# A change to a kernel

A Trainium2 kernel in raw Bass. Each change is traced through the code before it is run; then its result is given, and at the end why.

## The inputs

From the reference program:

~~~python
kernel_name = 'mk_xattn_ffn_d1_seqx_r8_1d4a5e'
~~~

The reference program's inputs, by name, type and shape:

~~~text
x: float32 [4, 256, 128]
ctx_768: float32 [4, 512, 96]
L0_xattn_Wq: float32 [128, 1024]
L0_xattn_Wk: float32 [96, 1024]
L0_xattn_Wv: float32 [96, 1024]
L0_xattn_Wo: float32 [1024, 128]
L0_xattn_bo: float32 [128]
L0_ffn_router_w: float32 [8, 128]
L0_ffn_router_b: float32 [8]
L0_ffn_w1: float32 [8, 128, 512]
L0_ffn_b1: float32 [8, 512]
L0_ffn_w2: float32 [8, 512, 128]
L0_ffn_b2: float32 [8, 128]
L0_ffn_gamma: float32 [128]
L0_ffn_beta: float32 [128]
~~~

## The kernel

This version passes the check below. Parts that the changes do not touch are left out, as marked.

~~~python
from contextlib import ExitStack
import concourse.bass as bass
from concourse import mybir
ALU = mybir.AluOpType
ACT = mybir.ActivationFunctionType
F32 = mybir.dt.float32
# ... lines 7 to 18 stand in the diff
    PAIRS = H // 2
    UNITS = B * PAIRS
# ... lines 21 to 28 stand in the diff
    with ExitStack() as ctx:
        def sb(name, shape, dt=F32):
            return ctx.enter_context(nc.sbuf_tensor(name, shape, dt))
        def bank(name):
            return ctx.enter_context(nc.psum_tensor(name, [P, 512], F32))
# ... lines 34 to 41 stand in the diff
        w1_sb = sb("w1_sb", [D, F])
        w2_sb = sb("w2_sb", [P, FC, D])
        b1_sb = sb("b1_sb", [P, FC])
        rows = sb("rows", [P, 4, D])
# ... lines 46 to 54 stand in the diff
        xn = sb("xn", [P, NT, D])
        values = sb("values", [P, KT, INNER])
        probs = sb("probs", [P, 4, NK])
        probsT = sb("probsT", [P, 2, 2, KT, NQ])
        negmax = sb("negmax", [P, 2, 4])
# ... lines 60 to 66 stand in the diff
        ve2, rs2 = sb("ve2", [P, TT]), sb("rs2", [P, TT])
        st3, mv3 = sb("st3", [P, TT, 6]), sb("mv3", [P, TT, 2])
        ve3, rs3 = sb("ve3", [P, TT]), sb("rs3", [P, TT])
        carrier2, carrier3 = sb("carrier2", [P, 1]), sb("carrier3", [P, 1])
        credits = sb("credits", [P, 4])
# ... lines 72 to 80 left out
        out_sb = sb("out_sb", [P, NT, D])
        score_bank = [bank(f"score_bank{i}") for i in range(4)]
        ptr_bank = bank("ptr_bank")
# ... lines 84 to 101 stand in the diff
        ptr_kept = sem("ptr_kept")
        pv_done, attn_kept, wo_done = sem("pv_done"), sem("attn_kept"), sem("wo_done")
        ln2_stats, ln2_aggr, ln2_eps, ln2_rstd = (sem(s) for s in ("ln2_stats", "ln2_aggr", "ln2_eps", "ln2_rstd"))
        t_made, tb2_made = sem("t_made"), sem("tb2_made")
        ffn_done = sem("ffn_done")
        ffn_kept = sem("ffn_kept")
        y_made, ln3_stats, ln3_aggr, ln3_eps, ln3_rstd = (sem(s) for s in ("y_made", "ln3_stats", "ln3_aggr", "ln3_eps", "ln3_rstd"))
        wo_kept = sem("wo_kept")
        x2b_made, yg_made = sem("x2b_made"), sem("yg_made")
        out_made, stored = sem("out_made"), sem("stored")
        tail_hid = sem("tail_hid")
        tail_relu = [sem("tail_relu_act"), sem("tail_relu_dve")]
        def cols(b, n):
            return slice(b * n, b * n + n) if isinstance(b, int) else bass.ds(b * n, n)
        def after(b):
            return nc.s_assert_within(b + 1, 1, B - 1,
                                      skip_runtime_bounds_check_because="used only where b < B - 1")
        def before(b):
            return (b * (B - 1)) // B
        def when(eng, holds, cond, emit):
            if holds:
                emit()
            else:
                with eng.If(cond()):
                    emit()
# ... lines 127 to 157 stand in the diff
            sp.wait_ge(stored, 16 * (B - 1 + TT))
        @block.gpsimd
        def _(pool):
            nc.gpsimd.memset(ident[:, :], 0.0).then_inc(consts_made, 1)
            nc.gpsimd.memset(neghalf[:, :], -0.5).then_inc(consts_made, 1)
            nc.gpsimd.memset(eps[:, :], EPS).then_inc(consts_made, 1)
# ... lines 164 to 184 stand in the diff
                return row.unsqueeze(1).to_broadcast([P, TT, D])
            with pool.Fori(0, B) as b:
                pool.wait_ge(ln2_aggr, b * TT + TT)
                nc.gpsimd.tensor_tensor(ve2[:, :], mv2[:, :, 1], eps[:, 0:TT], ALU.add).then_inc(ln2_eps, 1)
                pool.wait_ge(ln2_eps, b + 1)
                nc.gpsimd.tensor_tensor(rs2[:, :], ve2[:, :], neghalf[:, 0:TT], ALU.pow).then_inc(ln2_rstd, 1)
                nc.gpsimd.tensor_tensor(x2b[:, :, :], x2[:, :, :], per_tile(beta_b), ALU.add).then_inc(x2b_made, 1)
                pool.wait_ge(t_made, b * TT + TT)
                nc.gpsimd.tensor_tensor(tb2[:, :, :], t_sb[:, :, :], per_tile(b2_b), ALU.add).then_inc(tb2_made, 1)
                pool.wait_ge(ln3_aggr, b * TT + TT)
                nc.gpsimd.tensor_tensor(ve3[:, :], mv3[:, :, 1], eps[:, 0:TT], ALU.add).then_inc(ln3_eps, 1)
                pool.wait_ge(ln3_eps, b + 1)
# ... lines 197 to 218 stand in the diff
                nc.scalar.activation(probs[:, i, :], score_bank[i][:, :], ACT.Exp, bias=negmax[:, par, i:i + 1],
                                     accum_out=den[:, par, i:i + 1]).then_inc(exped, 1)
            def keep_transposed(n, par, i):
                h, qt = i // QT, i % QT
# ... lines 223 to 226 left out
            def keep_tT(fb):
                act.wait_ge(ffn_done, fb * 4 + 1)
                nc.scalar.activation(tT[:, :], pv_bank[:, 0:NQ], ACT.Copy).then_inc(ffn_kept, 1)
            def keep_hidden(fb, k):
                act.wait_ge(ffn_done, fb * 4 + 2 + k)
                for j in range(2):
                    c = 2 * k + j
# ... lines 234 to 260 stand in the diff
                    par, nxt = p % 2, (p + 1) % 2
                    n = b * (4 * PAIRS) + 4 * p
# ... lines 263 to 277 stand in the diff
                nc.scalar.activation(hid[:, c, :], score_bank[c][:, 0:NQ], ACT.Relu,
                                     bias=b1_sb[:, c:c + 1]).then_inc(tail_relu[0], 1)
        @block.vector
        def _(dve):
            def stats(st, mv, src, tiles, s_stats, s_aggr, base, carrier=None):
                for k, t in enumerate(tiles):
                    nc.vector.bn_stats(st[:, t, :], src[:, t, :]).then_inc(s_stats, 1)
                for k, t in enumerate(tiles):
                    if isinstance(base, int):
                        dve.wait_ge(s_stats, base + k + 1)
                    elif k == 0:
                        dve.wait_ge(s_stats, base + len(tiles))
                        nc.vector.memset(carrier[:, :], 0.0)
                    nc.vector.bn_aggr(mv[:, t, :], st[:, t, :]).then_inc(s_aggr, 1)
            def apply_norm(dst, src, mv, rs, t, s_made):
                nc.vector.tensor_scalar(dst[:, t, :], src[:, t, :], mv[:, t, 0:1], rs[:, t:t + 1],
# ... lines 294 to 313 stand in the diff
                                        negate=True).then_inc(maxed, 1)
            def row_rden(n, par, i):
                dve.wait_ge(exped, n + 1)
                nc.vector.reciprocal(rden[:, par, i:i + 1], den[:, par, i:i + 1]).then_inc(rden_made, 1)
            def row_norm(n, par, i):
                dve.wait_ge(rden_made, n + 1)
                nc.vector.tensor_scalar(probs[:, i, :], probs[:, i, :], rden[:, par, i:i + 1], None,
                                        ALU.mult).then_inc(normed, 1)
# ... lines 322 to 324 left out
            def residual(fb):
# ... lines 326 to 329 left out
                nc.vector.tensor_tensor(x2[:, :, :], wo_bank[:, 0:NQ].rearrange("p (t d) -> p t d", t=TT), xr,
                                        ALU.add).then_inc(wo_kept, 1)
                dve.wait_ge(wo_kept, fb + 2)
                stats(st2, mv2, x2, range(TT), ln2_stats, ln2_aggr, fb * TT, carrier2)
            def norm2(fb):
# ... lines 335 to 345 stand in the diff
                dve.wait_ge(ln3_rstd, fb + 1)
                for t in range(TT):
                    nc.vector.scalar_tensor_tensor(out=yg[:, t, :], in0=y_sb[:, t, :], scalar=mv3[:, t, 0:1],
                                                   in1=gamma_b, op0=ALU.subtract, op1=ALU.mult).then_inc(yg_made, 1)
                dve.wait_ge(x2b_made, fb + 1)
                for t in range(TT):
                    dve.wait_ge(yg_made, fb * TT + t + 1)
                    o = out_sb[:, fb * TT + t, :] if isinstance(fb, int) else \
                        out_sb[:, bass.ds(fb * TT + t, 1), :].rearrange("p t d -> p (t d)")
                    nc.vector.scalar_tensor_tensor(out=o, in0=yg[:, t, :], scalar=rs3[:, t:t + 1],
                                                   in1=x2b[:, t, :], op0=ALU.mult, op1=ALU.add).then_inc(out_made, 1)
# ... lines 357 to 397 stand in the diff
                        def scores_part():
                            if i:
# ... lines 400 to 404 left out
                        if i == 0:
                            row_norm(n + 3, par, 3)
                            if p == 1:
                                when(dve, False, lambda: b > 0, lambda: residual(before(b)))
# ... lines 409 to 419 stand in the diff
            residual(B - 1)
            norm2(B - 1)
            for c in range(1, FC, 2):
# ... lines 423 to 429 stand in the diff
            def three(dst, w, m, start=True):
                (w_hi, w_lo), (m_hi, m_lo) = w, m
# ... lines 432 to 462 stand in the diff
                                              ident[:, :])
                ins.then_inc(transposed, 1)
            def times_values(p, par, key_tiles):
                for kt in key_tiles:
                    for h in range(2):
                        c = (2 * p + h) * DH
                        ins = nc.tensor.matmul(pv_bank[h * DH:h * DH + DH, 0:NQ], values[:, kt, c:c + DH],
# ... lines 470 to 472 left out
            def out_project(p, par):
                for t in range(TT):
                    ins = nc.tensor.matmul(wo_bank[:, t * D:t * D + D], attnT[:, par, t * P:t * P + P],
# ... lines 476 to 478 left out
            def ffn_piece(k, fb):
                if k == 0:
                    pe.wait_ge(t_made, fb * TT + TT)
                    for t in range(TT):
                        ins = nc.tensor.transpose(pv_bank[:, t * P:t * P + P], t_sb[:, t, :], ident[:, :])
                elif k < 3:
                    pe.wait_ge(ffn_kept, fb * 4 + 4 + k)
                    for j in range(2):
                        c = 2 * (k - 1) + j
                        ins = nc.tensor.matmul(pv_bank[:, j * NQ:j * NQ + NQ], w1_sb[:, c * P:c * P + P], tT[:, :],
                                               start=True, stop=True)
                else:
                    pe.wait_ge(ffn_kept, fb * 4 + 4 + 3)
                    for t in range(TT):
                        for c in range(FC):
# ... lines 494 to 526 stand in the diff
                for p in range(PAIRS):
                    par, nxt = p % 2, (p + 1) % 2
                    u = b * PAIRS + p
                    n = b * (4 * PAIRS) + 4 * p
                    for i in range(4):
# ... lines 532 to 546 stand in the diff
                                if p >= 4:
                                    pe.wait_ge(ffn_kept, b * 4 + p - 3)
# ... lines 549 to 580 stand in the diff
            out_project(PAIRS - 1, 1)
            ffn_piece(0, B - 1)
            pe.wait_ge(ffn_kept, B * 4 + 1)
# ... lines 584 to 586 left out
            for c in range(FC):
                pe.wait_ge(tail_relu[c % 2], c // 2 + 1)
                for t in range(TT):
                    ins = nc.tensor.matmul(pv_bank[:, t * D:t * D + D], hid[:, c, t * P:t * P + P], w2_sb[:, c, :],
                                           start=(c == 0 and t == 0), stop=(c == FC - 1), skip_group_check=True)
            ins.then_inc(ffn_done, 1)
def kernel(x, ctx_768, L0_xattn_Wq, L0_xattn_Wk, L0_xattn_Wv, L0_xattn_Wo, L0_xattn_bo,
           L0_ffn_router_w, L0_ffn_router_b, L0_ffn_w1, L0_ffn_b1, L0_ffn_w2, L0_ffn_b2,
           L0_ffn_gamma, L0_ffn_beta):
    import numpy as np
    import concourse.bacc as bacc
# ... lines 598 to 610 stand in the diff
        "w1": np.asarray(L0_ffn_w1)[0],
        "b1T": np.asarray(L0_ffn_b1)[0].reshape(-1, P).T,
# ... lines 613 to 625 left out
~~~

## The check

Each version is built for the chip and then run in the instruction-level simulator with its race detector on. The run must end, and the outputs must be finite and agree with the reference within bounds. A version can fail by a data race, a semaphore race, a deadlock, NaN or inf, wrong values, a read of memory that it has not written, or a refusal by the build. The simulator fills memory that was never written with NaN and refuses most reads of bytes that still belong to an earlier tile. The race detector takes semaphore waits and drains, with what follows from them, as order. Queue order serves between TensorE's matmuls and transposes, except in the row-tile case below; on another engine it does not order a compute instruction's write after an earlier compute instruction's read, whatever the distance. It also counts as data races, when nothing orders them, two engines on one PSUM bank and 32-partition quadrant, reads included; two matmuls from different row tiles of one tiling mode into one bank and quadrant; and two Pool instructions in which different Q7 cores both read or both write the same 16 partitions, the cores being counted from each operand's start partition. A wait on an engine's compute instruction covers its earlier compute instructions. Most reads of SBUF or PSUM bytes last written under another tensor's name are refused, padding included.

## Change 1, to the kernel above

~~~diff
--- before.py
+++ after.py
@@ -7,12 +7,13 @@
 F32R = mybir.dt.float32r
 AX_X = mybir.AxisListType.X
 EPS = 1e-5
-def xattn_ffn_kernel(nc, x, ctxT, WqT, WkT, Wv, Wo, bo, w1, b1T, w2, b2, gamma, beta, out):
+def xattn_ffn_kernel(nc, x, ctxT, Wq, Wk, Wv, Wo, bo, w1, b1T, w2, b2, gamma, beta, out):
     P = 128
     N, D = x.shape
     C, NKB = ctxT.shape
-    DH, H, _ = WqT.shape
-    INNER = H * DH
+    INNER = Wq.shape[1]
+    DH = 64
+    H = INNER // DH
     F = w1.shape[1]
     B = 4
     NQ, NK = N // B, NKB // B
@@ -21,8 +22,7 @@
     QT, KT, TT = NQ // P, NK // P, NQ // P
     NT = N // P
     FC = F // P
-    GH = 4
-    GT = 4
+    LN_GROUPS = ((0, 2), (2, 6), (6, 8))
     HALF = INNER // 2
     SCALE = DH ** -0.5
     assert D == P and NK == 512 and QT == 2 and KT == 4 and FC == 4 and PAIRS == 8 and C <= P
@@ -34,8 +34,8 @@
         def sem(name):
             return ctx.enter_context(nc.semaphore(name))
         x_sb = sb("x_sb", [P, NT, D])
-        wqT_sb = sb("wqT_sb", [DH, H, D])
-        wkT_sb = sb("wkT_sb", [DH, H, C])
+        wq_sb = sb("wq_sb", [D, INNER])
+        wk_sb = sb("wk_sb", [C, INNER])
         ctx_sb = sb("ctx_sb", [C, NKB])
         wv_sb = sb("wv_sb", [C, INNER])
         wo_sb = sb("wo_sb", [P, PAIRS, D])
@@ -46,9 +46,12 @@
         bo_b, b2_b, gamma_b, beta_b = (rows[:, k, :] for k in range(4))
         ctx_hi, ctx_lo = sb("ctx_hi", [C, NKB], F32R), sb("ctx_lo", [C, NKB], F32R)
         wv_hi, wv_lo = sb("wv_hi", [C, INNER], F32R), sb("wv_lo", [C, INNER], F32R)
-        a_hi, a_lo = sb("a_hi", [D, H, C], F32R), sb("a_lo", [D, H, C], F32R)
+        wq_hi, wq_lo = sb("wq_hi", [D, INNER], F32R), sb("wq_lo", [D, INNER], F32R)
+        wk_hi, wk_lo = sb("wk_hi", [C, INNER], F32R), sb("wk_lo", [C, INNER], F32R)
         xnT_hi, xnT_lo = sb("xnT_hi", [D, N], F32R), sb("xnT_lo", [D, N], F32R)
-        t_hi, t_lo = sb("t_hi", [C, 2, 2 * NQ], F32R), sb("t_lo", [C, 2, 2 * NQ], F32R)
+        q_hh = sb("q_hh", [P, 2, 2, NQ], F32R)
+        k_hl = sb("k_hl", [P, 2, 2, NK], F32R)
+        q_lo = sb("q_lo", [P, 2, NQ], F32R)
         cv_hi = [sb(f"cv_hi{h}", [C, NK], F32R) for h in range(2)]
         cv_lo = [sb(f"cv_lo{h}", [C, NK], F32R) for h in range(2)]
         ident = sb("ident", [P, P])
@@ -60,7 +63,7 @@
         den = sb("den", [P, 2, 4])
         rden = sb("rden", [P, 2, 4])
         attnT = sb("attnT", [P, 2, NQ])
-        neghalf, eps = sb("neghalf", [P, GT]), sb("eps", [P, GT])
+        neghalf, eps = sb("neghalf", [P, NT]), sb("eps", [P, NT])
         st1, mv1 = sb("st1", [P, NT, 6]), sb("mv1", [P, NT, 2])
         ve1, rs1 = sb("ve1", [P, NT]), sb("rs1", [P, NT])
         st2, mv2 = sb("st2", [P, TT, 6]), sb("mv2", [P, TT, 2])
@@ -84,18 +87,23 @@
         pv_bank = bank("pv_bank")
         proj_bank = bank("proj_bank")
         wo_bank = bank("wo_bank")
-        ld_x, ld_wqk, ld_ctx, ld_wv = sem("ld_x"), sem("ld_wqk"), sem("ld_ctx"), sem("ld_wv")
+        ld_x0, ld_x1, ld_wq, ld_wk, ld_wv = sem("ld_x0"), sem("ld_x1"), sem("ld_wq"), sem("ld_wk"), sem("ld_wv")
+        ld_ctx0, ld_ctx1 = sem("ld_ctx0"), sem("ld_ctx1")
         ld_wo, ld_ffn, ld_rows = sem("ld_wo"), sem("ld_ffn"), sem("ld_rows")
         ld_cv = [sem("ld_cv0"), sem("ld_cv1")]
         consts_made = sem("consts_made")
         ctx_hi_made, ctx_lo_made = sem("ctx_hi_made"), sem("ctx_lo_made")
         ctx_rest = sem("ctx_rest")
+        wk_hi_made, wk_lo_made = sem("wk_hi_made"), sem("wk_lo_made")
+        wq_hi_made, wq_lo_made = sem("wq_hi_made"), sem("wq_lo_made")
         wv_hi_made, wv_lo_made = sem("wv_hi_made"), sem("wv_lo_made")
-        a_done, a_hi_made, a_lo_made = sem("a_done"), sem("a_hi_made"), sem("a_lo_made")
+        w_rest = sem("w_rest")
         ln1_stats, ln1_aggr, ln1_eps, ln1_rstd = sem("ln1_stats"), sem("ln1_aggr"), sem("ln1_eps"), sem("ln1_rstd")
         xn_made, xT_done, xT_hi_made, xT_lo_made = sem("xn_made"), sem("xT_done"), sem("xT_hi_made"), sem("xT_lo_made")
         xbo_made = sem("xbo_made")
-        proj_done, t_hi_made, t_lo_made = sem("proj_done"), sem("t_hi_made"), sem("t_lo_made")
+        q_done, q_hi_made, q_lo_made = sem("q_done"), sem("q_hi_made"), sem("q_lo_made")
+        q_doubled = [sem("q_doubled0"), sem("q_doubled1")]
+        k_done, k_hi_made, k_lo_made = sem("k_done"), sem("k_hi_made"), sem("k_lo_made")
         v_done, v_kept = sem("v_done"), sem("v_kept")
         scored, maxed, exped = sem("scored"), sem("maxed"), sem("exped")
         rden_made, normed, transposed = sem("rden_made"), sem("normed"), sem("transposed")
@@ -127,31 +135,51 @@
         block = ctx.enter_context(nc.Block())
         @block.sync
         def _(sp):
-            sp.dma_start(x_sb[:, :, :], x.rearrange("(t p) d -> p t d", p=P)).then_inc(ld_x, 16)
+            xt = x.rearrange("(t p) d -> p t d", p=P)
+            sp.dma_start(x_sb[:, 0:TT, :], xt[:, 0:TT, :]).then_inc(ld_x0, 16)
+            sp.dma_start(wk_sb[:, :], Wk).then_inc(ld_wk, 16)
             sp.dma_start(wv_sb[:, :], Wv).then_inc(ld_wv, 16)
+            sp.dma_start(x_sb[:, TT:NT, :], xt[:, TT:NT, :]).then_inc(ld_x1, 16)
+            def double_queries(u, par):
+                sp.wait_ge(q_hi_made, u + 1)
+                for h in range(2):
+                    src, dst = slice(h * DH, h * DH + DH), slice(DH - h * DH, P - h * DH)
+                    sp.dma_start(q_hh[dst, par, h, :].bitcast(F32), q_hh[src, par, h, :].bitcast(F32)).then_inc(q_doubled[par], 16)
+            def move_context(half, bb):
+                for dst, src in ((cv_hi[half], ctx_hi), (cv_lo[half], ctx_lo)):
+                    sp.dma_start(dst[:, :].bitcast(F32), src[:, cols(bb, NK)].bitcast(F32)).then_inc(ld_cv[half], 16)
+            double_queries(0, 0)
+            double_queries(1, 1)
             for k, row in enumerate((bo, b2, gamma, beta)):
                 sp.dma_start(rows[:, k, :], row.partition_broadcast(P)).then_inc(ld_rows, 16)
-            sp.dma_start(wo_sb[:, :, :], Wo.rearrange("(q p) d -> p q d", p=P)).then_inc(ld_wo, 16)
+            sp.wait_ge(ctx_hi_made, 1)
+            sp.wait_ge(ctx_lo_made, 1)
+            move_context(1, 0)
             sp.dma_start(w1_sb[:, :], w1).then_inc(ld_ffn, 16)
             sp.dma_start(w2_sb[:, :, :], w2.rearrange("(c p) d -> p c d", p=P)).then_inc(ld_ffn, 16)
             sp.dma_start(b1_sb[:, :], b1T).then_inc(ld_ffn, 16)
-            def move_context(half, bb):
-                for dst, src in ((cv_hi[half], ctx_hi), (cv_lo[half], ctx_lo)):
-                    sp.dma_start(dst[:, :].bitcast(F32), src[:, cols(bb, NK)].bitcast(F32)).then_inc(ld_cv[half], 16)
-            sp.wait_ge(ctx_hi_made, 1)
-            sp.wait_ge(ctx_lo_made, 1)
-            move_context(1, 0)
+            def store(fb):
+                sp.dma_start(out[cols(fb, NQ), :].rearrange("(t p) d -> p t d", p=P),
+                             out_sb[:, cols(fb, TT), :]).then_inc(stored, 16)
             with sp.Fori(0, B) as b:
-                with sp.If(b < B - 1):
-                    sp.wait_ge(ctx_rest, b * 2 + 2)
-                    sp.wait_ge(v_done, b * 8 + 4)
-                    move_context(0, after(b))
-                    sp.wait_ge(v_done, b * 8 + 8)
-                    move_context(1, after(b))
-                with sp.If(b > 0):
-                    sp.wait_ge(out_made, b * TT + 1)
-                    sp.dma_start(out[cols(before(b), NQ), :].rearrange("(t p) d -> p t d", p=P),
-                                 out_sb[:, cols(before(b), TT), :]).then_inc(stored, 16)
+                for p in range(PAIRS):
+                    when(sp, p < PAIRS - 2, lambda: b < B - 1,
+                         lambda: double_queries(b * PAIRS + p + 2, p % 2))
+                    if p == 2:
+                        with sp.If(b < B - 1):
+                            sp.wait_ge(ctx_rest, b * 2 + 2)
+                            sp.wait_ge(v_done, b * 8 + 4)
+                            move_context(0, after(b))
+                    if p == 4:
+                        with sp.If(b < B - 1):
+                            sp.wait_ge(v_done, b * 8 + 8)
+                            move_context(1, after(b))
+                    if p == 1:
+                        with sp.If(b > 1):
+                            sp.wait_ge(out_made, before(b) * TT + 1)
+                            store(before(before(b)))
+            sp.wait_ge(out_made, (B - 1) * TT + 1)
+            store(B - 2)
             for t in range((B - 1) * TT, NT):
                 sp.wait_ge(out_made, t + 2)
                 sp.dma_start(out[t * P:t * P + P, :], out_sb[:, t, :]).then_inc(stored, 16)
@@ -164,21 +192,33 @@
             pool.wait_ge(consts_made, 3)
             nc.gpsimd.affine_select(out=ident[:, :], in_=ident[:, :], compare_op=ALU.not_equal, fill=1.0,
                                     base=0, pattern=[[-1, P]], channel_multiplier=1).then_inc(consts_made, 1)
-            for g in range(NT // GT):
-                tiles = slice(g * GT, g * GT + GT)
-                pool.wait_ge(ln1_aggr, g * GT + GT)
-                nc.gpsimd.tensor_tensor(ve1[:, tiles], mv1[:, tiles, 1], eps[:, :], ALU.add).then_inc(ln1_eps, 1)
+            def rstd1(g):
+                tiles = slice(*LN_GROUPS[g])
+                pool.wait_ge(ln1_aggr, tiles.stop)
+                nc.gpsimd.tensor_tensor(ve1[:, tiles], mv1[:, tiles, 1], eps[:, tiles], ALU.add).then_inc(ln1_eps, 1)
                 pool.wait_ge(ln1_eps, g + 1)
-                nc.gpsimd.tensor_tensor(rs1[:, tiles], ve1[:, tiles], neghalf[:, :], ALU.pow).then_inc(ln1_rstd, 1)
-            pool.wait_ge(ld_ctx, 16)
+                nc.gpsimd.tensor_tensor(rs1[:, tiles], ve1[:, tiles], neghalf[:, tiles], ALU.pow).then_inc(ln1_rstd, 1)
+            def split(hi, lo, full, s_made, base):
+                nc.gpsimd.tensor_copy(hi, full).then_inc(s_made, 1)
+                pool.wait_ge(s_made, base + 1)
+                nc.gpsimd.tensor_tensor(lo, full, hi.bitcast(F32), ALU.subtract).then_inc(s_made, 1)
+            rstd1(0)
+            upper = slice(HALF, INNER)
+            pool.wait_ge(ld_wv, 16)
+            split(wv_hi[:, upper], wv_lo[:, upper], wv_sb[:, upper], w_rest, 0)
+            rstd1(1)
+            rstd1(2)
+            pool.wait_ge(ld_wk, 16)
+            split(wk_hi[:, upper], wk_lo[:, upper], wk_sb[:, upper], w_rest, 2)
+            pool.wait_ge(ld_wq, 16)
+            split(wq_hi[:, upper], wq_lo[:, upper], wq_sb[:, upper], w_rest, 4)
+            pool.wait_ge(ld_ctx1, 16)
             for b in range(1, B):
                 c = cols(b, NK)
-                nc.gpsimd.tensor_copy(ctx_hi[:, c], ctx_sb[:, c]).then_inc(ctx_rest, 1)
-                pool.wait_ge(ctx_rest, 2 * b - 1)
-                nc.gpsimd.tensor_tensor(ctx_lo[:, c], ctx_sb[:, c], ctx_hi[:, c].bitcast(F32),
-                                        ALU.subtract).then_inc(ctx_rest, 1)
+                split(ctx_hi[:, c], ctx_lo[:, c], ctx_sb[:, c], ctx_rest, 2 * b - 2)
             pool.wait_ge(ld_rows, 4 * 16)
-            pool.wait_ge(ld_x, 16)
+            pool.wait_ge(ld_x0, 16)
+            pool.wait_ge(ld_x1, 16)
             nc.gpsimd.tensor_tensor(xbo[:, :, :], x_sb[:, :, :],
                                     bo_b.unsqueeze(1).to_broadcast([P, NT, D]), ALU.add).then_inc(xbo_made, 1)
             def per_tile(row):
@@ -197,22 +237,29 @@
                 nc.gpsimd.tensor_tensor(rs3[:, :], ve3[:, :], neghalf[:, 0:TT], ALU.pow).then_inc(ln3_rstd, 1)
         @block.scalar
         def _(act):
-            act.dma_start(wqT_sb[:, :, :], WqT).then_inc(ld_wqk, 16)
-            act.dma_start(wkT_sb[:, :, :], WkT).then_inc(ld_wqk, 16)
-            act.dma_start(ctx_sb[:, :], ctxT).then_inc(ld_ctx, 16)
-            def keep_a_hi(g):
-                act.wait_ge(a_done, g + 1)
-                nc.scalar.activation(a_hi[:, GH * g:GH * g + GH, :].rearrange("d h c -> d (h c)"),
-                                     score_bank[g][:, 0:GH * C], ACT.Copy, scale=SCALE).then_inc(a_hi_made, 1)
+            act.dma_start(ctx_sb[:, 0:NK], ctxT[:, 0:NK]).then_inc(ld_ctx0, 16)
+            act.dma_start(wq_sb[:, :], Wq).then_inc(ld_wq, 16)
+            act.dma_start(ctx_sb[:, NK:NKB], ctxT[:, NK:NKB]).then_inc(ld_ctx1, 16)
+            act.dma_start(wo_sb[:, :, :], Wo.rearrange("(q p) d -> p q d", p=P)).then_inc(ld_wo, 16)
             def keep_xT_hi(g, src):
+                lo, hi = LN_GROUPS[g]
                 act.wait_ge(xT_done, g + 1)
-                nc.scalar.activation(xnT_hi[:, 512 * g:512 * g + 512], src[:, :], ACT.Copy).then_inc(xT_hi_made, 1)
-            def keep_t_hi(u, par):
-                act.wait_ge(proj_done, u + 1)
-                nc.scalar.activation(t_hi[:, par, :], proj_bank[0:C, :], ACT.Copy).then_inc(t_hi_made, 1)
-            def keep_values(n, half, kt):
+                nc.scalar.activation(xnT_hi[:, lo * P:hi * P], src[:, 0:(hi - lo) * P], ACT.Copy).then_inc(xT_hi_made, 1)
+            def keep_q_hi(u, par, src=proj_bank):
+                act.wait_ge(q_done, u + 1)
+                for h in range(2):
+                    r = slice(h * DH, h * DH + DH)
+                    ins = nc.scalar.activation(q_hh[r, par, h, :], src[r, 0:NQ], ACT.Copy, scale=SCALE)
+                ins.then_inc(q_hi_made, 1)
+            def keep_k_hi(u, par, src=proj_bank):
+                act.wait_ge(k_done, u + 1)
+                for h in range(2):
+                    r = slice(h * DH, h * DH + DH)
+                    ins = nc.scalar.activation(k_hl[r, par, h, :], src[r, :], ACT.Copy)
+                ins.then_inc(k_hi_made, 1)
+            def keep_values(n, half, kt, src=proj_bank):
                 act.wait_ge(v_done, n + 1)
-                nc.scalar.activation(values[:, kt, half * HALF:half * HALF + HALF], proj_bank[:, :],
+                nc.scalar.activation(values[:, kt, half * HALF:half * HALF + HALF], src[:, :],
                                      ACT.Copy).then_inc(v_kept, 1)
             def exp_tile(n, par, i):
                 act.wait_ge(maxed, n + 1)
@@ -234,27 +281,28 @@
                     ins = nc.scalar.activation(hid[:, c, :], pv_bank[:, j * NQ:j * NQ + NQ], ACT.Relu,
                                                bias=b1_sb[:, c:c + 1])
                 ins.then_inc(ffn_kept, 1)
-            act.wait_ge(ld_ctx, 16)
-            nc.scalar.activation(ctx_hi[:, 0:NK], ctx_sb[:, 0:NK], ACT.Copy).then_inc(ctx_hi_made, 1)
-            act.wait_ge(ld_wv, 16)
-            for half in range(2):
-                c = slice(half * HALF, half * HALF + HALF)
-                nc.scalar.activation(wv_hi[:, c], wv_sb[:, c], ACT.Copy).then_inc(wv_hi_made, 1)
-            keep_a_hi(0)
+            def high_half(hi, full, s_loaded, s_made):
+                act.wait_ge(s_loaded, 16)
+                nc.scalar.activation(hi, full, ACT.Copy).then_inc(s_made, 1)
+            high_half(ctx_hi[:, 0:NK], ctx_sb[:, 0:NK], ld_ctx0, ctx_hi_made)
+            high_half(wk_hi[:, 0:HALF], wk_sb[:, 0:HALF], ld_wk, wk_hi_made)
+            high_half(wq_hi[:, 0:HALF], wq_sb[:, 0:HALF], ld_wq, wq_hi_made)
+            high_half(wv_hi[:, 0:HALF], wv_sb[:, 0:HALF], ld_wv, wv_hi_made)
+            keep_k_hi(0, 0, score_bank[0])
             keep_xT_hi(0, ptr_bank)
-            for g in range(1, H // GH):
-                keep_a_hi(g)
-            keep_t_hi(0, 0)
+            keep_q_hi(0, 0, proj_bank)
+            keep_k_hi(1, 1, score_bank[1])
+            keep_q_hi(1, 1, wo_bank)
+            exp_tile(0, 0, 0)
+            keep_values(0, 0, 0, score_bank[2])
+            keep_values(1, 0, 1, score_bank[3])
+            exp_tile(1, 0, 1)
             keep_xT_hi(1, pv_bank)
-            keep_values(0, 0, 0)
-            keep_t_hi(1, 1)
-            keep_values(1, 0, 1)
-            exp_tile(0, 0, 0)
-            exp_tile(1, 0, 1)
-            keep_values(2, 0, 2)
             exp_tile(2, 0, 2)
+            keep_values(2, 0, 2, ptr_bank)
             exp_tile(3, 0, 3)
-            keep_values(3, 0, 3)
+            keep_xT_hi(2, wo_bank)
+            keep_values(3, 0, 3, proj_bank)
             act.wait_ge(ld_ffn, 3 * 16)
             with act.Fori(0, B) as b:
                 for p in range(PAIRS):
@@ -263,15 +311,18 @@
                     for i in range(4):
                         keep_transposed(n + i, par, i)
                         when(act, p < PAIRS - 1, lambda: b < B - 1, lambda: exp_tile(n + 4 + i, nxt, i))
+                        if i == 0:
+                            when(act, p < PAIRS - 2, lambda: b < B - 1,
+                                 lambda: keep_q_hi(b * PAIRS + p + 2, par))
                         if i == 1:
                             when(act, p < PAIRS - 2, lambda: b < B - 1,
-                                 lambda: keep_t_hi(b * PAIRS + p + 2, par))
+                                 lambda: keep_k_hi(b * PAIRS + p + 2, par))
+                    when(act, p < 4, lambda: b < B - 1,
+                         lambda: keep_values(b * 8 + 4 + p, 1 if p < 4 else 0, p % 4))
                     if p == 3:
                         when(act, False, lambda: b > 0, lambda: keep_tT(before(b)))
                     if p in (4, 5):
                         when(act, False, lambda: b > 0, lambda: keep_hidden(before(b), p - 4))
-                    when(act, p < 4, lambda: b < B - 1,
-                         lambda: keep_values(b * 8 + 4 + p, 1 if p < 4 else 0, p % 4))
             keep_tT(B - 1)
             for c in range(0, FC, 2):
                 act.wait_ge(tail_hid, c + 1)
@@ -294,20 +345,25 @@
                                         ALU.subtract, ALU.mult).then_inc(s_made, 1)
             def low_half(lo, full, hi, s_made):
                 nc.vector.tensor_tensor(lo, full, hi.bitcast(F32), ALU.subtract).then_inc(s_made, 1)
-            def keep_a_lo(g):
-                heads = slice(GH * g, GH * g + GH)
-                dve.wait_ge(a_hi_made, g + 1)
-                nc.vector.scalar_tensor_tensor(out=a_lo[:, heads, :].rearrange("d h c -> d (h c)"),
-                                               in0=score_bank[g][:, 0:GH * C], scalar=SCALE,
-                                               in1=a_hi[:, heads, :].rearrange("d h c -> d (h c)").bitcast(F32),
-                                               op0=ALU.mult, op1=ALU.subtract).then_inc(a_lo_made, 1)
             def keep_xT_lo(g, src):
-                c = slice(512 * g, 512 * g + 512)
+                lo, hi = LN_GROUPS[g]
                 dve.wait_ge(xT_hi_made, g + 1)
-                low_half(xnT_lo[:, c], src[:, :], xnT_hi[:, c], xT_lo_made)
-            def keep_t_lo(u, par):
-                dve.wait_ge(t_hi_made, u + 1)
-                low_half(t_lo[:, par, :], proj_bank[0:C, :], t_hi[:, par, :], t_lo_made)
+                low_half(xnT_lo[:, lo * P:hi * P], src[:, 0:(hi - lo) * P], xnT_hi[:, lo * P:hi * P], xT_lo_made)
+            def keep_q_lo(u, par, src=proj_bank):
+                dve.wait_ge(q_hi_made, u + 1)
+                for h in range(2):
+                    r = slice(h * DH, h * DH + DH)
+                    ins = nc.vector.scalar_tensor_tensor(out=q_lo[r, par, :], in0=src[r, 0:NQ], scalar=SCALE,
+                                                         in1=q_hh[r, par, h, :].bitcast(F32),
+                                                         op0=ALU.mult, op1=ALU.subtract)
+                ins.then_inc(q_lo_made, 1)
+            def keep_k_lo(u, par, src=proj_bank):
+                dve.wait_ge(k_hi_made, u + 1)
+                for h in range(2):
+                    r, across = slice(h * DH, h * DH + DH), slice(DH - h * DH, P - h * DH)
+                    ins = nc.vector.tensor_tensor(k_hl[across, par, h, :], src[r, :],
+                                                  k_hl[r, par, h, :].bitcast(F32), ALU.subtract)
+                ins.then_inc(k_lo_made, 1)
             def row_max(n, par, i):
                 dve.wait_ge(scored, n + 1)
                 nc.vector.tensor_reduce(negmax[:, par, i:i + 1], score_bank[i][:, :], AX_X, ALU.max,
@@ -335,11 +391,12 @@
                 dve.wait_ge(ln2_rstd, fb + 1)
                 for t in range(TT):
                     apply_norm(t_sb, x2, mv2, rs2, t, t_made)
-            def finish_y(fb, done, kept):
+            def finish_y(fb, done):
                 dve.wait_ge(ffn_done, done)
                 dve.wait_ge(tb2_made, fb + 1)
                 nc.vector.tensor_tensor(y_sb[:, :, :], pv_bank[:, 0:NQ].rearrange("p (t d) -> p t d", t=TT),
                                         tb2[:, :, :], ALU.add).then_inc(ffn_kept, 1)
+            def y_stats(fb, kept):
                 dve.wait_ge(ffn_kept, kept)
                 stats(st3, mv3, y_sb, range(TT), ln3_stats, ln3_aggr, fb * TT, carrier3)
             def last_sum(fb):
@@ -357,41 +414,54 @@
             nc.vector.memset(credits[:, 0:1], 0.0).then_inc(ffn_kept, 4)
             nc.vector.memset(credits[:, 1:2], 0.0).then_inc(wo_kept, 1)
             nc.vector.memset(credits[:, 2:3], 0.0).then_inc(out_made, 1)
-            dve.wait_ge(ld_x, 16)
-            stats(st1, mv1, x_sb, range(0, GT), ln1_stats, ln1_aggr, 0)
-            stats(st1, mv1, x_sb, range(GT, NT), ln1_stats, ln1_aggr, GT)
+            nc.vector.memset(credits[:, 3:4], 0.0).then_inc(ptr_kept, 1)
+            def stats1(g):
+                stats(st1, mv1, x_sb, range(*LN_GROUPS[g]), ln1_stats, ln1_aggr, LN_GROUPS[g][0])
+            def norm1(g):
+                dve.wait_ge(ln1_rstd, g + 1)
+                for t in range(*LN_GROUPS[g]):
+                    apply_norm(xn, x_sb, mv1, rs1, t, xn_made)
+            dve.wait_ge(ld_x0, 16)
+            stats1(0)
             dve.wait_ge(ctx_hi_made, 1)
             low_half(ctx_lo[:, 0:NK], ctx_sb[:, 0:NK], ctx_hi[:, 0:NK], ctx_lo_made)
-            dve.wait_ge(ln1_rstd, 1)
-            for t in range(GT):
-                apply_norm(xn, x_sb, mv1, rs1, t, xn_made)
-            for half in range(2):
-                c = slice(half * HALF, half * HALF + HALF)
-                dve.wait_ge(wv_hi_made, half + 1)
-                low_half(wv_lo[:, c], wv_sb[:, c], wv_hi[:, c], wv_lo_made)
-            keep_a_lo(0)
+            dve.wait_ge(wk_hi_made, 1)
+            low_half(wk_lo[:, 0:HALF], wk_sb[:, 0:HALF], wk_hi[:, 0:HALF], wk_lo_made)
+            norm1(0)
+            dve.wait_ge(wq_hi_made, 1)
+            low_half(wq_lo[:, 0:HALF], wq_sb[:, 0:HALF], wq_hi[:, 0:HALF], wq_lo_made)
+            keep_k_lo(0, 0, score_bank[0])
             keep_xT_lo(0, ptr_bank)
-            dve.wait_ge(xT_lo_made, 1)
-            nc.vector.memset(credits[:, 3:4], 0.0).then_inc(ptr_kept, 1)
-            for g in range(1, H // GH):
-                keep_a_lo(g)
-            keep_t_lo(0, 0)
-            dve.wait_ge(ln1_rstd, 2)
-            for t in range(GT, NT):
-                apply_norm(xn, x_sb, mv1, rs1, t, xn_made)
+            dve.wait_ge(wv_hi_made, 1)
+            low_half(wv_lo[:, 0:HALF], wv_sb[:, 0:HALF], wv_hi[:, 0:HALF], wv_lo_made)
+            keep_q_lo(0, 0, proj_bank)
+            keep_k_lo(1, 1, score_bank[1])
+            dve.wait_ge(ld_x1, 16)
+            stats1(1)
+            keep_q_lo(1, 1, wo_bank)
+            row_max(0, 0, 0)
+            norm1(1)
+            row_rden(0, 0, 0)
+            row_max(1, 0, 1)
+            row_norm(0, 0, 0)
+            stats1(2)
+            row_rden(1, 0, 1)
+            row_max(2, 0, 2)
+            row_norm(1, 0, 1)
             keep_xT_lo(1, pv_bank)
-            keep_t_lo(1, 1)
-            for i in range(4):
-                row_max(i, 0, i)
-                if i:
-                    row_rden(i - 1, 0, i - 1)
-                    row_norm(i - 1, 0, i - 1)
+            norm1(2)
+            row_rden(2, 0, 2)
+            row_max(3, 0, 3)
+            row_norm(2, 0, 2)
+            keep_xT_lo(2, wo_bank)
             with dve.Fori(0, B) as b:
                 for p in range(PAIRS):
                     par, nxt = p % 2, (p + 1) % 2
                     n = b * (4 * PAIRS) + 4 * p
                     for i in range(4):
                         if i == 0:
+                            if p == 7:
+                                when(dve, False, lambda: b > 0, lambda: finish_y(before(b), before(b) * 4 + 4))
                             row_rden(n + 3, par, 3)
                         if i == 3:
                             when(dve, p > 0, lambda: b > 0, lambda: keep_attn(b * PAIRS + p - 1, nxt))
@@ -409,11 +479,13 @@
                             if p == 2:
                                 when(dve, False, lambda: b > 0, lambda: norm2(before(b)))
                             if p == 7:
-                                when(dve, False, lambda: b > 0,
-                                     lambda: finish_y(before(b), before(b) * 4 + 4, before(b) * 4 + 8))
+                                when(dve, False, lambda: b > 0, lambda: y_stats(before(b), before(b) * 4 + 8))
+                        if i == 1:
+                            when(dve, p < PAIRS - 2, lambda: b < B - 1,
+                                 lambda: keep_q_lo(b * PAIRS + p + 2, par))
                         if i == 2:
                             when(dve, p < PAIRS - 2, lambda: b < B - 1,
-                                 lambda: keep_t_lo(b * PAIRS + p + 2, par))
+                                 lambda: keep_k_lo(b * PAIRS + p + 2, par))
                     if p == 7:
                         when(dve, False, lambda: b > 0, lambda: last_sum(before(b)))
             keep_attn(UNITS - 1, 1)
@@ -423,7 +495,8 @@
                 dve.wait_ge(tail_hid, c + 1)
                 nc.vector.tensor_scalar(hid[:, c, :], score_bank[c][:, 0:NQ], b1_sb[:, c:c + 1], 0.0,
                                         ALU.add, ALU.max).then_inc(tail_relu[1], 1)
-            finish_y(B - 1, (B - 1) * 4 + 2, B * 4 + 2)
+            finish_y(B - 1, (B - 1) * 4 + 2)
+            y_stats(B - 1, B * 4 + 2)
             last_sum(B - 1)
         @block.tensor
         def _(pe):
@@ -432,31 +505,29 @@
                 nc.tensor.matmul(dst, w_hi, m_hi, start=start, stop=False)
                 nc.tensor.matmul(dst, w_hi, m_lo, start=False, stop=False)
                 return nc.tensor.matmul(dst, w_lo, m_hi, start=False, stop=True)
-            def make_a(g):
-                for j in range(GH):
-                    h = GH * g + j
-                    ins = nc.tensor.matmul(score_bank[g][:, j * C:j * C + C], wqT_sb[:, h, :], wkT_sb[:, h, :],
-                                           start=True, stop=True)
-                ins.then_inc(a_done, 1)
             def transpose_x(g, dst):
-                pe.wait_ge(xn_made, GT * g + GT)
-                for j in range(GT):
-                    ins = nc.tensor.transpose(dst[:, j * P:j * P + P], xn[:, GT * g + j, :], ident[:, :])
+                lo, hi = LN_GROUPS[g]
+                pe.wait_ge(xn_made, hi)
+                for t in range(lo, hi):
+                    ins = nc.tensor.transpose(dst[:, (t - lo) * P:(t - lo) * P + P], xn[:, t, :], ident[:, :])
                 ins.then_inc(xT_done, 1)
-            def project(p, bb):
-                for h in range(2):
-                    hh = 2 * p + h
-                    ins = three(proj_bank[0:C, h * NQ:h * NQ + NQ], (a_hi[:, hh, :], a_lo[:, hh, :]),
-                                (xnT_hi[:, cols(bb, NQ)], xnT_lo[:, cols(bb, NQ)]))
-                ins.then_inc(proj_done, 1)
-            def value_piece(chi, clo, half, kt):
+            def project_q(p, bb, dst=proj_bank):
+                c = slice(p * P, p * P + P)
+                three(dst[:, 0:NQ], (wq_hi[:, c], wq_lo[:, c]),
+                      (xnT_hi[:, cols(bb, NQ)], xnT_lo[:, cols(bb, NQ)])).then_inc(q_done, 1)
+            def project_k(p, bb, dst=proj_bank):
+                c = slice(p * P, p * P + P)
+                three(dst[:, :], (wk_hi[:, c], wk_lo[:, c]),
+                      (ctx_hi[:, cols(bb, NK)], ctx_lo[:, cols(bb, NK)])).then_inc(k_done, 1)
+            def value_piece(chi, clo, half, kt, dst=proj_bank):
                 k, c = slice(kt * P, kt * P + P), slice(half * HALF, half * HALF + HALF)
-                three(proj_bank[:, :], (chi[:, k], clo[:, k]), (wv_hi[:, c], wv_lo[:, c])).then_inc(v_done, 1)
-            def score(par, i, bb):
+                three(dst[:, :], (chi[:, k], clo[:, k]), (wv_hi[:, c], wv_lo[:, c])).then_inc(v_done, 1)
+            def score(par, i):
                 h, qt = i // QT, i % QT
-                q = slice(h * NQ + qt * P, h * NQ + qt * P + P)
-                three(score_bank[i][:, :], (t_hi[:, par, q], t_lo[:, par, q]),
-                      (ctx_hi[:, cols(bb, NK)], ctx_lo[:, cols(bb, NK)])).then_inc(scored, 1)
+                q, r = slice(qt * P, qt * P + P), slice(h * DH, h * DH + DH)
+                nc.tensor.matmul(score_bank[i][:, :], q_hh[:, par, h, q], k_hl[:, par, h, :], start=True, stop=False)
+                nc.tensor.matmul(score_bank[i][:, :], q_lo[r, par, q], k_hl[r, par, h, :],
+                                 start=False, stop=True).then_inc(scored, 1)
             def transpose_probs(i):
                 for kt in range(KT):
                     ins = nc.tensor.transpose(ptr_bank[:, kt * P:kt * P + P], probs[:, i, kt * P:kt * P + P],
@@ -494,33 +565,35 @@
                             ins = nc.tensor.matmul(pv_bank[:, t * D:t * D + D], hid[:, c, t * P:t * P + P],
                                                    w2_sb[:, c, :], start=(c == 0), stop=(c == FC - 1))
                 ins.then_inc(ffn_done, 1)
-            pe.wait_ge(ld_wqk, 32)
-            for g in range(H // GH):
-                make_a(g)
+            pe.wait_ge(ctx_lo_made, 1)
+            pe.wait_ge(wk_lo_made, 1)
+            project_k(0, 0, score_bank[0])
+            project_k(1, 0, score_bank[1])
             pe.wait_ge(consts_made, 4)
             transpose_x(0, ptr_bank)
-            pe.wait_ge(a_lo_made, 1)
+            pe.wait_ge(wq_lo_made, 1)
             pe.wait_ge(xT_lo_made, 1)
-            project(0, 0)
+            project_q(0, 0, proj_bank)
+            project_q(1, 0, wo_bank)
+            pe.wait_ge(wv_lo_made, 1)
+            value_piece(ctx_hi, ctx_lo, 0, 0, score_bank[2])
+            value_piece(ctx_hi, ctx_lo, 0, 1, score_bank[3])
+            value_piece(ctx_hi, ctx_lo, 0, 2, ptr_bank)
+            pe.wait_ge(q_lo_made, 1)
+            pe.wait_ge(k_lo_made, 1)
+            pe.wait_ge(q_doubled[0], 32)
+            score(0, 0)
+            value_piece(ctx_hi, ctx_lo, 0, 3, proj_bank)
+            pe.wait_ge(k_lo_made, 2)
+            score(0, 1)
             transpose_x(1, pv_bank)
-            pe.wait_ge(ctx_lo_made, 1)
-            pe.wait_ge(wv_lo_made, 2)
-            pe.wait_ge(t_lo_made, 1)
-            value_piece(ctx_hi, ctx_lo, 0, 0)
             pe.wait_ge(v_kept, 1)
-            project(1, 0)
-            pe.wait_ge(t_lo_made, 2)
-            value_piece(ctx_hi, ctx_lo, 0, 1)
-            pe.wait_ge(a_lo_made, 4)
-            score(0, 0, 0)
-            score(0, 1, 0)
+            score(0, 2)
             pe.wait_ge(v_kept, 2)
-            value_piece(ctx_hi, ctx_lo, 0, 2)
-            score(0, 2, 0)
-            score(0, 3, 0)
-            pe.wait_ge(v_kept, 3)
-            value_piece(ctx_hi, ctx_lo, 0, 3)
-            pe.wait_ge(xT_lo_made, 2)
+            score(0, 3)
+            pe.wait_ge(q_lo_made, 2)
+            transpose_x(2, wo_bank)
+            pe.wait_ge(xT_lo_made, 3)
             pe.wait_ge(ld_wo, 16)
             pe.wait_ge(ld_ffn, 3 * 16)
             with pe.Fori(0, B) as b:
@@ -532,15 +605,27 @@
                         def next_score():
                             pe.wait_ge(exped, n + i + 1)
                             if i == 0:
-                                pe.wait_ge(t_lo_made, u + 2)
-                                if p == PAIRS - 1:
-                                    pe.wait_ge(ctx_rest, b * 2 + 2)
-                            score(nxt, i, after(b) if p == PAIRS - 1 else b)
+                                pe.wait_ge(q_lo_made, u + 2)
+                                pe.wait_ge(k_lo_made, u + 2)
+                                pe.wait_ge(q_doubled[nxt], b * (32 * PAIRS // 2) + 32 * ((p + 1) // 2 + 1))
+                            score(nxt, i)
                         when(pe, p < PAIRS - 1, lambda: b < B - 1, next_score)
                         pe.wait_ge(normed, n + i + 1)
+                        if i == 0 and p == 0:
+                            pe.wait_ge(v_kept, b * 8 + 4)
                         pe.wait_ge(ptr_kept, n + i + 1)
                         transpose_probs(i)
                         if i == 0:
+                            def next_queries():
+                                if p == 5:
+                                    with pe.If(b < B - 1):
+                                        pe.wait_ge(v_kept, b * 8 + 4 + p)
+                                else:
+                                    pe.wait_ge(v_kept, b * 8 + 4 + p)
+                                if p == 2:
+                                    pe.wait_ge(w_rest, 6)
+                                project_q((p + 2) % PAIRS, b if p < PAIRS - 2 else after(b))
+                            when(pe, p < PAIRS - 2, lambda: b < B - 1, next_queries)
                             def prev_values():
                                 if p in (1, 5):
                                     pe.wait_ge(v_kept, b * 8 + 4 + p - 1)
@@ -549,32 +634,32 @@
                                 times_values((p - 1) % PAIRS, nxt, range(0, KT // 2))
                             when(pe, p > 0, lambda: b > 0, prev_values)
                         if i == 1:
-                            def next_project():
-                                if p == 5:
-                                    with pe.If(b < B - 1):
-                                        pe.wait_ge(v_kept, b * 8 + 4 + p)
-                                else:
-                                    pe.wait_ge(v_kept, b * 8 + 4 + p)
-                                project((p + 2) % PAIRS, b if p < PAIRS - 2 else after(b))
-                            when(pe, p < PAIRS - 2, lambda: b < B - 1, next_project)
+                            def next_keys():
+                                pe.wait_ge(q_lo_made, u + 3)
+                                if p == 6:
+                                    pe.wait_ge(ctx_rest, b * 2 + 2)
+                                project_k((p + 2) % PAIRS, b if p < PAIRS - 2 else after(b))
+                            when(pe, p < PAIRS - 2, lambda: b < B - 1, next_keys)
                         if i == 2:
                             when(pe, p > 0, lambda: b > 0,
                                  lambda: times_values((p - 1) % PAIRS, nxt, range(KT // 2, KT)))
                         if i == 3:
+                            def next_value_piece():
+                                pe.wait_ge(k_lo_made, u + 3)
+                                if p == 0:
+                                    pe.wait_ge(w_rest, 2)
+                                half = 1 if p < 4 else 0
+                                pe.wait_ge(ld_cv[half], (b + 1) * 32)
+                                value_piece(cv_hi[half], cv_lo[half], half, p % 4)
+                            when(pe, p < 4, lambda: b < B - 1, next_value_piece)
                             def prev_project():
                                 pe.wait_ge(attn_kept, u)
+                                if 3 <= p <= 6:
+                                    when(pe, False, lambda: b > 0, lambda: ffn_piece(p - 3, before(b)))
                                 if p == 1:
                                     pe.wait_ge(wo_kept, b + 1)
                                 out_project((p - 1) % PAIRS, nxt)
                             when(pe, p > 0, lambda: b > 0, prev_project)
-                            if 3 <= p <= 6:
-                                when(pe, False, lambda: b > 0, lambda: ffn_piece(p - 3, before(b)))
-                            def next_value_piece():
-                                pe.wait_ge(t_lo_made, u + 3)
-                                half = 1 if p < 4 else 0
-                                pe.wait_ge(ld_cv[half], (b + 1) * 32)
-                                value_piece(cv_hi[half], cv_lo[half], half, p % 4)
-                            when(pe, p < 4, lambda: b < B - 1, next_value_piece)
             pe.wait_ge(ptr_kept, UNITS * 4 + 1)
             times_values(PAIRS - 1, 1, range(KT))
             pe.wait_ge(attn_kept, UNITS)
@@ -598,13 +683,12 @@
     from concourse.bass_utils import run_bass_kernel_spmd
     B, NQ, D = x.shape
     C = ctx_768.shape[2]
-    H, DH, P = 16, 64, 128
-    Wq, Wk = np.asarray(L0_xattn_Wq), np.asarray(L0_xattn_Wk)
+    P = 128
     arrays = {
         "x": np.asarray(x).reshape(B * NQ, D),
         "ctxT": np.asarray(ctx_768).transpose(2, 0, 1).reshape(C, -1),
-        "WqT": Wq.reshape(D, H, DH).transpose(2, 1, 0),
-        "WkT": Wk.reshape(C, H, DH).transpose(2, 1, 0),
+        "Wq": np.asarray(L0_xattn_Wq),
+        "Wk": np.asarray(L0_xattn_Wk),
         "Wv": np.asarray(L0_xattn_Wv),
         "Wo": np.asarray(L0_xattn_Wo),
         "bo": np.asarray(L0_xattn_bo),
~~~

### Trace

1. Hunks in order.
 - Signature and constants: Wq/Wk arrive untransposed; `LN_GROUPS` (0,2),(2,6),(6,8) replaces GH/GT.
 - SBUF: `wq_sb`, `wk_sb` and their hi/lo halves replace the `a_*` tensors; `q_hh`, `k_hl`, `q_lo` replace `t_*`; `neghalf`/`eps` widen to NT.
 - Semaphores: split loads, `w_rest`, `q_*`, `k_*`, `q_doubled[2]`.
 - SP: `double_queries`, reordered loads, stores one batch later.
 - Pool: three rstd groups, splits of the upper weight halves.
 - ACT: `keep_q_hi`, `keep_k_hi`, prologue reads from named banks.
 - DVE: `keep_q_lo`, `keep_k_lo`, `finish_y` cut in two, `ptr_kept` credit moved.
 - PE: `project_q`, `project_k`, two-matmul `score`, new prologue and loop waits.
 - Host: new weight arrays.

2. Score arithmetic. For h=0, `q_hh` holds q_hi in rows 0-63, and SP copies it to rows 64-127. `k_hl` holds k_hi in rows 0-63 and k_lo in rows 64-127. The first matmul (K=128) gives q_hi·k_hi + q_hi·k_lo, and the second, over `r` (K=64), adds q_lo·k_hi. h=1 mirrors this. Could different row tiles meet in one bank? Bank i always has h = i//2, so its K=64 matmuls keep one row tile. The formula is sound.

3. `q_doubled` counts. Each unit adds 32 to its parity's semaphore. The wait is `b * (32 * PAIRS // 2) + 32 * ((p + 1) // 2 + 1)`. b=0,p=0: unit 1, parity 1, 32, its first. p=1: unit 2, parity 0, 64, its second. p=7: unit 8, parity 0, 160, its fifth. b=1,p=0: unit 9, 128+32=160, the fifth on parity 1. All match. Could two doublings of one parity overlap? The next one waits for `q_hi_made`, which follows `project_q`, which PE issues after its wait on the earlier full count. That closes it.

4. Overwriting `q_hh`. `keep_q_hi(u+2)` waits on `q_done` u+3. PE issues that `project_q` after all four scores of unit u (issued during unit u-1), and a wait on PE's later instruction covers its earlier ones. Hence no write meets a score read.

5. `proj_bank` in the loop: q at i=0, k at i=1, value piece at i=3. `project_q` waits `v_kept` b*8+4+p; b=0,p=0 needs 4, which the prologue supplies. `next_keys` waits `q_lo_made` u+3, after DVE's last read of the query. `next_value_piece` waits `k_lo_made` u+3. At b=3,p=5 the `v_kept` wait is skipped, but `next_score` has waited `k_lo_made` u+2, which covers unit 30's keys. The rotation is closed by these waits.

6. SP stores. `out_made` has a credit of 1. At b=2, `before(b)`=1, so the wait is 3 and batch 0 is stored; at b=3 the wait is 5 and batch 1 is stored. After the loop the wait of 7 precedes batch 2, then 8 and 9 precede tiles 6 and 7. `stored` ends at 16*5=80, equal to 16*(B-1+TT). SP's wait for `v_done` b*8+8 at p=4 follows that trip's doubling, and PE reaches that count at p=3 without needing a later doubling. No cycle appears here.

7. Pool's `w_rest`: values upper reaches 2, keys 4, queries 6. PE waits 2 before the first half-1 value piece and 6 at p=2 before `project_q(4)`, whose columns start at 512 = HALF. Key columns 512 onward come later on PE. These are ordered.

8. Prologue banks, PE against its readers. PE runs:
 `project_k(0, 0, score_bank[0])`
 `project_k(1, 0, score_bank[0])`
 ACT runs `keep_k_hi(0, 0, score_bank[0])` and later `keep_k_hi(1, 1, score_bank[1])`; DVE runs `keep_k_lo(0, 0, score_bank[0])` and `keep_k_lo(1, 1, score_bank[1])`. The destination of the second projection is not the bank its readers name.

9. Is anything ordering the second projection after the readers of the first? Between the two calls PE has no wait; `project_k` itself has none. The first ends with `k_done` = 1, the second with 2. `keep_k_hi(0)` waits `k_done` >= 1, so it is ordered after the first group only. The second group's three matmuls write all 128 partitions and all 512 columns of `score_bank[0]`. ACT's read of `src[r, :]` and those matmuls touch one bank and the same quadrants with no order either way. The next PE waits, `consts_made` 4 and `xn_made` 2, come too late to help. DVE's `keep_k_lo(0)` waits only `k_hi_made` 1, so it too is unordered against the second group.

10. Could ACT's later queue position save it? Before `keep_k_hi(0)` ACT waits for ld_wq and ld_wv, so the second group may well have finished in time. Elapsed time is not order: no semaphore that ACT has waited on carries the second group. The Trainium skill's PSUM page says that a TensorE write and a ScalarE or VectorE access in one bank and quadrant must be guarded by semaphore, since the hardware does not arbitrate.

11. What follows from the same line. Unit 0's keys would be replaced by unit 1's. `keep_k_hi(1)` reads `score_bank[1]`, which no printed PE instruction has written before it: `score(0, 1)` comes only after `pe.wait_ge(k_lo_made, 2)`. That would be a read of unwritten PSUM (NaN). On ACT it stands after `keep_k_hi(0)`, `keep_xT_hi(0)` and `keep_q_hi(0)`, so it is met later.

12. Remaining prologue banks. q of unit 0 in `proj_bank` is read before `value_piece` kt=3, by `q_lo_made` 1. q of unit 1 in `wo_bank` is read before `transpose_x(2)`, by `q_lo_made` 2. `score_bank[2]` and `[3]` are freed by `v_kept` 1 and 2. `ptr_bank` carries transposed x until `xT_lo_made` 1, then value piece 2; the loop's first probability transpose follows `v_kept` 4. These are consistent, which leaves the `project_k` pair as the odd one.

13. Weighing. The unordered write and read of `score_bank[0]` exists on every schedule and is met at the first key evacuation. The unwritten read of `score_bank[1]` is also certain but later on the same ACT queue; wrong scores would come after both. The forecast is a data race on a PSUM bank in the prologue, with an unwritten read as the second possibility should the race go unreported.

Verdict before the run: it fails with a data race (chance of passing: 3 in 100).

### Result

The version passed the check.

## Why change 1 passed

A near version failed with a semaphore race:

~~~text
SemaphoreRace: PE (I-1418) waits for semaphore $135 q_doubled >= 32, which can be met by SP (I-57) (incremented it to 16), SP (I-58) (incremented it to 32) and also by SP (I-60) (incremented it to 48), SP (I-61) (incremented it to 64): on hardware the wait may pass after either.
~~~

From that version to this one:

~~~diff
--- before.py
+++ after.py
@@ -102,5 +102,6 @@
         xn_made, xT_done, xT_hi_made, xT_lo_made = sem("xn_made"), sem("xT_done"), sem("xT_hi_made"), sem("xT_lo_made")
         xbo_made = sem("xbo_made")
-        q_done, q_hi_made, q_lo_made, q_doubled = sem("q_done"), sem("q_hi_made"), sem("q_lo_made"), sem("q_doubled")
+        q_done, q_hi_made, q_lo_made = sem("q_done"), sem("q_hi_made"), sem("q_lo_made")
+        q_doubled = [sem("q_doubled0"), sem("q_doubled1")]
         k_done, k_hi_made, k_lo_made = sem("k_done"), sem("k_hi_made"), sem("k_lo_made")
         v_done, v_kept = sem("v_done"), sem("v_kept")
@@ -144,5 +145,5 @@
                 for h in range(2):
                     src, dst = slice(h * DH, h * DH + DH), slice(DH - h * DH, P - h * DH)
-                    sp.dma_start(q_hh[dst, par, h, :].bitcast(F32), q_hh[src, par, h, :].bitcast(F32)).then_inc(q_doubled, 16)
+                    sp.dma_start(q_hh[dst, par, h, :].bitcast(F32), q_hh[src, par, h, :].bitcast(F32)).then_inc(q_doubled[par], 16)
             def move_context(half, bb):
                 for dst, src in ((cv_hi[half], ctx_hi), (cv_lo[half], ctx_lo)):
@@ -581,5 +582,5 @@
             pe.wait_ge(q_lo_made, 1)
             pe.wait_ge(k_lo_made, 1)
-            pe.wait_ge(q_doubled, 32)
+            pe.wait_ge(q_doubled[0], 32)
             score(0, 0)
             value_piece(ctx_hi, ctx_lo, 0, 3, proj_bank)
@@ -607,5 +608,5 @@
                                 pe.wait_ge(q_lo_made, u + 2)
                                 pe.wait_ge(k_lo_made, u + 2)
-                                pe.wait_ge(q_doubled, u * 32 + 64)
+                                pe.wait_ge(q_doubled[nxt], b * (32 * PAIRS // 2) + 32 * ((p + 1) // 2 + 1))
                             score(nxt, i)
                         when(pe, p < PAIRS - 1, lambda: b < B - 1, next_score)
~~~

The near version broke at the doubling of the queries. SP can run both `double_queries(0, 0)` and `double_queries(1, 1)` before PE passes its first wait on `q_doubled`, and no PE wait on that semaphore separates them. In the near version all four DMAs raised one `q_doubled`. The message says that `>= 32` could be met by I-57 and I-58, and also by I-60 and I-61. The latter are likely unit 1's copies.

`.then_inc(q_doubled[par], 16)` and `pe.wait_ge(q_doubled[0], 32)` leave unit 0's two copies as the only early increments of that semaphore: 16 + 16 = 32.

The next copies of parity 0 belong to unit 2. SP first waits `q_hi_made` 3. That follows `q_done` 3, which comes from a `project_q` that PE issues after the wait for 32. Parity 1 is alike: unit 3's copies follow the `project_q` at p=1, after PE's wait on `q_doubled[1]` at p=0.

The loop target is `b * (32 * PAIRS // 2) + 32 * ((p + 1) // 2 + 1)`. It gives 160 at b=0, p=7, the fifth doubling of parity 0.

The rule comes from the message. The Trainium skill's DMA page agrees: one semaphore per in-flight slot, since DMAs sharing one can fill each other's count.

On a chip. No chip run of this version is shown, and a pass in the simulator leaves that open.

The trace in hindsight. Step 8 is wrong. It quotes `project_k(1, 0, score_bank[0])`, but the added line is `project_k(1, 0, score_bank[1])`. The destination was not compared with the diff again once it disagreed with both readers, `keep_k_hi(1, 1, score_bank[1])` and `keep_k_lo(1, 1, score_bank[1])`.

With the right bank, unit 1's keys never touch `score_bank[0]`. `keep_k_hi` for unit 1 reads what `k_done` 2 covers, and `score(0, 1)` overwrites that bank only after `pe.wait_ge(k_lo_made, 2)`.

Steps 9 to 11 and 13 rest on the misquote and fall with it, as does step 12's remark about an odd pair. The second fault named, an unwritten read of `score_bank[1]`, is not in the passing version.

Step 3 asked the deciding question and closed it correctly for parities in the loop. It did not note that units 0 and 1 can both be doubled before PE passes its first wait on `q_doubled`, where the split into two semaphores matters.

To carry over. When several DMAs can be in flight before a consumer's wait, check that only the increments meant for that wait can reach its count, with a semaphore per slot and the increments of the slot's next reuse ordered after the wait or after the increments that it counts. When a producer's bank seems to disagree with every reader's, compare the quoted line with the diff before building a finding on it.
